# A change to a kernel

A Trainium2 kernel in Tile. Each change is traced through the code before it is run; then its result is given, and at the end why.

## The inputs

From the reference program:

~~~python
kernel_name = 'mk_conv_seq_d2_conv_nchw256_6d8f5b'
~~~

The reference program's inputs, by name, type and shape:

~~~text
x: float32 [4, 256, 64, 64]
L0_conv_wq: float32 [32, 256]
L0_conv_bq: float32 [32]
L0_conv_wk: float32 [32, 256]
L0_conv_bk: float32 [32]
L0_conv_wv: float32 [256, 256]
L0_conv_bv: float32 [256]
L0_conv_gamma: float32 [1]
L1_conv_gn1_w: float32 [256]
L1_conv_gn1_b: float32 [256]
L1_conv_f_w: float32 [96, 256]
L1_conv_f_b: float32 [96]
L1_conv_v_w: float32 [96, 256]
L1_conv_v_b: float32 [96]
L1_conv_proj_w: float32 [256, 96]
L1_conv_proj_b: float32 [256]
L1_conv_sim_alpha: float32 []
L1_conv_sim_beta: float32 []
L1_conv_ls1: float32 [256]
L1_conv_gn2_w: float32 [256]
L1_conv_gn2_b: float32 [256]
L1_conv_mlp_w1: float32 [1024, 256]
L1_conv_mlp_b1: float32 [1024]
L1_conv_mlp_w2: float32 [256, 1024]
L1_conv_mlp_b2: float32 [256]
L1_conv_ls2: float32 [256]
L1_conv_dw_w: float32 [256]
L1_conv_dw_g: float32 [256]
L1_conv_dw_b: float32 [256]
L1_conv_dw_m: float32 [256]
L1_conv_dw_v: float32 [256]
L1_conv_pw_w: float32 [256, 256]
L1_conv_pw_g: float32 [256]
L1_conv_pw_b: float32 [256]
L1_conv_pw_m: float32 [256]
L1_conv_pw_v: float32 [256]
~~~

## The kernel

This version passes the check below. Parts that the changes do not touch are left out, as marked.

~~~python
from contextlib import ExitStack
import concourse.bass as bass
import concourse.tile as tile
from concourse import mybir
from concourse.masks import make_identity
from concourse._compat import with_exitstack
F32 = mybir.dt.float32
AF = mybir.ActivationFunctionType
ALU = mybir.AluOpType
AX = mybir.AxisListType
P = 128
B, C, H, W = 4, 256, 64, 64
N = H * W
KC = C // P
NB = 512
NBLK = N // NB
XT = 1024
D = 32
# ... lines 19 to 25 left out
LEAD, SLOTS = 10, 10
PC = [
    "gn1_w", "gn1_b", "gn2_w", "gn2_b", "ls1", "proj_b", "ls2", "mlp_b2",
# ... lines 29 to 31 left out
NPV = 14
# ... lines 33 to 35 left out
def attention_then_cluster_block(
    ctx: ExitStack,
    tc: tile.TileContext,
    x: bass.AP,
    wqk: bass.AP,
    wv: bass.AP,
    wfv: bass.AP,
    wproj: bass.AP,
    w1: bass.AP,
    w2: bass.AP,
    wpw: bass.AP,
    pc: bass.AP,
    pv: bass.AP,
    bv: bass.AP,
    v_b: bass.AP,
    consts: bass.AP,
    out: bass.AP,
):
    nc = tc.nc
    PSUM = bass.MemoryType.PSUM
    const = ctx.enter_context(tc.tile_pool(name="const", bufs=1))
    big = ctx.enter_context(tc.tile_pool(name="big", bufs=1))
    spool = ctx.enter_context(tc.tile_pool(name="spool", bufs=N // XT + SLOTS))
    swap = ctx.enter_context(tc.tile_pool(name="swap", bufs=1))
    work = ctx.enter_context(tc.tile_pool(name="work", bufs=2))
    small = ctx.enter_context(tc.tile_pool(name="small", bufs=2))
    ps_s = ctx.enter_context(tc.tile_pool(name="ps_s", bufs=2, space=PSUM))
    ps_a = ctx.enter_context(tc.tile_pool(name="ps_a", bufs=1, space=PSUM))
    ps_m = ctx.enter_context(tc.tile_pool(name="ps_m", bufs=2, space=PSUM))
    dram = ctx.enter_context(tc.tile_pool(name="dram", bufs=2, space=bass.MemoryType.DRAM))
    def everywhere(dst, rows, name):
# ... lines 67 to 96 stand in the diff
    nc.gpsimd.memset(pool_w, 0.0)
    nc.sync.dma_start(
        out=pool_w[:, :, :16], in_=consts[:, K_POOL : K_POOL + P].rearrange("p (j s) -> p j s", j=8)
    )
    own_w = {}
    def load_mix(b):
        own_w["mix"] = swap.tile([P, KC, 2, 2 * ED + 32], F32, tag="mix", name=f"mix_{b}")
        for f in range(2):
            nc.sync.dma_start(
                out=own_w["mix"][:, :, f, 16 : 16 + 2 * ED],
                in_=wfv.rearrange("(k p) m -> p k m", p=P),
            )
    load_mix("first")
    fvb = const.tile([P, 2 * ED], F32, name="fvb")
    nc.sync.dma_start(out=fvb[:, ED:], in_=v_b.partition_broadcast(P))
    wproj_s = const.tile([ED + 1, C], F32, name="wproj_s")
    nc.sync.dma_start(out=wproj_s[:ED], in_=wproj)
    ipb = PC.index("proj_b")
    nc.sync.dma_start(out=wproj_s[ED:, :], in_=pc[:, ipb : ipb + 1].rearrange("c o -> o c"))
    wpw_s = loaded("wpw_s", wpw.rearrange("(k p) m -> p k m", p=P), [P, KC, C])
    pw_q = [wpw_s[:, k, h * P : (h + 1) * P] for k in range(KC) for h in range(2)]
    nc.gpsimd.tensor_tensor(pw_q[1], pw_q[1], pw_q[3], ALU.add)
    nc.gpsimd.tensor_scalar(pw_q[3], pw_q[3], -1.0, None, ALU.mult)
    ident = const.tile([P, P], F32, name="ident")
    make_identity(nc, ident)
    ones = const.tile([P, P], F32, name="ones")
    nc.gpsimd.memset(ones, 1.0)
    avg = const.tile([P, P], F32, name="avg")
    nc.gpsimd.memset(avg, 1.0 / P)
# ... lines 126 to 130 left out
    def par(name, k=None):
        i = PC.index(name)
        return pc_s[:, :, i] if k is None else pc_s[:, k, i : i + 1]
    def pvc(name, p=P, off=0):
        i = PV[name] + off
        return pv_s[:p, i : i + 1]
# ... lines 137 to 148 left out
    fb_w = pv_s[:ED, PV["f_b"] : PV["f_b"] + 1].to_broadcast([ED, P])
# ... lines 150 to 158 left out
        _, w_cd, _, w_d = own_w["q"]
        nc.gpsimd.tensor_tensor(w_cd, w_cd, w_d, ALU.add)
        nc.gpsimd.tensor_scalar(w_d, w_d, -1.0, None, ALU.mult)
    def derived():
        for s, e, g, v, m, b_ in (
            (dw_d, dw_e, "dw_g", "dw_v", "dw_m", "dw_b"),
            (pw_s, pw_e, "pw_g", "pw_v", "pw_m", "pw_b"),
        ):
            rsqrt(s, par(v), BN_EPS)
            nc.vector.tensor_tensor(s, s, par(g), ALU.mult)
            nc.vector.tensor_tensor(e, s, par(m), ALU.mult)
            nc.vector.tensor_tensor(e, par(b_), e, ALU.subtract)
        nc.vector.tensor_tensor(dw_d, dw_d, par("dw_w"), ALU.mult)
        nc.vector.tensor_tensor(lsb1, par("ls2"), par("mlp_b2"), ALU.mult)
        nc.vector.tensor_tensor(lsb1, lsb1, dw_d, ALU.mult)
        nc.vector.tensor_tensor(dw_e, dw_e, lsb1, ALU.add)
        nc.vector.tensor_scalar(gbv, gbv, pvc("gamma"), None, ALU.mult)
        nc.vector.tensor_scalar(ab, pv_s[:, PV["alpha"] : PV["alpha"] + 2], 0.5, None, ALU.mult)
        tps = ps_m.tile([P, NB], F32, tag="m", name="wf_p")
        for k in range(KC):
            nc.tensor.transpose(
                tps[:ED, k * P : (k + 1) * P], own_w["mix"][:, k, 0, 16 : 16 + ED], ident
            )
        nc.tensor.matmul(tps[:, C : C + ED], fb_w, ident[:ED, :ED], start=True, stop=True)
        nc.vector.tensor_copy(wf_t, tps[:ED, :C])
        nc.vector.tensor_copy(fvb[:, :ED], tps[:, C : C + ED])
    gab = const.tile([P, 2 * KC], F32, name="gab")
    probe = const.tile([P, 1], F32, name="probe")
    nc.gpsimd.memset(probe, 1.0)
    def table(f):
        nc.scalar.activation(probe, probe, f)
    def group_norm(b, which, stats, fill, meanwhile=lambda: None):
        nm = f"{which}_{b}"
        mv = small.tile([P, 2], F32, tag="mv", name=f"mv_{nm}")
        nc.vector.bn_aggr(mv, stats.rearrange("p i s -> p (i s)"))
# ... lines 194 to 200 stand in the diff
            mv[:, 1:2], dv[:, 0:1], dv[:, 0:1], mv[:, 1:2], ALU.mult, ALU.add
        )
        nc.vector.tensor_scalar(dv[:, 1:2], dv[:, 1:2], -1.0, None, ALU.mult)
        ps2 = ps_a.tile([P, NB], F32, tag="a1", name=f"gnv_{nm}")
        nc.tensor.matmul(ps2[:, 0:1], avg, mv[:, 1:2], start=True, stop=True)
        rstd = small.tile([P, 1], F32, tag="rstd", name=f"rstd_{nm}")
        rsqrt(rstd, ps2[:, 0:1], GN_EPS, meanwhile)
        fill(3 if which == "gn1" else 1)
        if which == "gn2":
            table(AF.Gelu_apprx_tanh)
        ga = small.tile([P, KC], F32, tag="ga", name=f"ga_{nm}")
        gb = small.tile([P, KC], F32, tag="gb", name=f"gb_{nm}")
        nc.vector.tensor_scalar(ga, par(f"{which}_w"), rstd, None, ALU.mult)
        nc.vector.scalar_tensor_tensor(gb, ga, dv[:, 1:2], par(f"{which}_b"), ALU.mult, ALU.add)
        return ga, gb
    def block(tiles, k, nb):
        o = (nb % 2) * NB
        return tiles[nb // 2][:, k, o : o + NB]
    class Parts:
        pass
    def attention(b, xs):
        own = {}
        stats = small.tile([P, 2 * NBLK, 6], F32, tag="stats", name=f"st1_{b}")
        cells = small.tile([P, KC, NBLK, 4], F32, tag="cells", name=f"cells_{b}")
        qs, slots, mxs, accs, tops, rdens, ts = {}, {}, {}, {}, {}, {}, {}
        def k_half(i):
            if i == 0:
                own["k"] = big.tile([P, GRP, P], F32, tag="k", name=f"k_{b}")
            ps = ps_m.tile([P, 2, 2, P], F32, tag="m", name=f"kp_{b}_{i}")
            for t in range(2):
                for k in range(KC):
                    for r in range(RG):
                        nc.tensor.matmul(
                            ps[r * D : (r + 1) * D, t],
                            wqk_s[:, k, 1],
                            xs[2 * i + t][:, k].rearrange("p (g r n) -> p r g n", g=2, r=RG)[:, r],
                            start=(k == 0),
                            stop=(k == KC - 1),
                        )
            nc.scalar.activation(
                own["k"][:, 4 * i : 4 * i + 4, :].rearrange("p (t g) n -> p t g n", t=2),
                ps,
                AF.Identity,
                bias=bqk_s[:, 1:2],
            )
        vps = {}
        def v_half(i):
# ... lines 248 to 251 left out
            o = (i * P) % XT
            for k in range(KC):
                nc.tensor.matmul(
                    vps[0][:, i % 2, :],
                    xs[i * P // XT][:, k, o : o + P],
# ... lines 257 to 265 left out
        def q_four(i):
            ps = ps_m.tile([P, NB], F32, tag="m", name=f"qp_{b}_{i}")
            for k in range(KC):
                for r in range(RG):
                    nc.tensor.matmul(
                        ps[r * D : (r + 1) * D],
                        wqk_s[:, k, 0],
                        block(xs, k, 4 * i + r),
                        start=(k == 0),
                        stop=(k == KC - 1),
                    )
            own["q"] = work.tile([P, NB], F32, tag="q4", bufs=1, name=f"q4_{b}_{i}")
            nc.scalar.activation(own["q"], ps, AF.Identity, bias=bqk_s[:, 0:1])
        def q_block(nb, dma=nc.scalar):
            qs[nb] = work.tile([P, NB], F32, tag="q", name=f"q_{b}_{nb}")
            r = nb % 4
            for g in range(RG):
                dma.dma_start(
                    out=qs[nb][g * D : (g + 1) * D], in_=own["q"][r * D : (r + 1) * D]
                )
        def score(u, hooks=None, later=None):
            nb, g = divmod(u, GRP)
            q_s, k_s = qs[nb], own["k"]
            pool, tag = (swap, "w1") if u % (SLOTS + 1) == SLOTS else (spool, "s")
            s = slots[u] = pool.tile([P, RG, NB], F32, tag=tag, name=f"s_{b}_{u}")
            halves = [
                ps_s.tile([P, 2, NB], F32, tag="s", name=f"sc_{b}_{u}_{h}") for h in range(2)
            ]
            for r in range(RG):
                rows = slice(r * D, (r + 1) * D)
                nc.tensor.matmul(
                    halves[r // 2][:, r % 2, :], k_s[rows, g, :], q_s[rows, :], start=True, stop=True
                )
            if g == 0:
                tops[nb] = work.tile([P, 2, NB], F32, tag="top", bufs=1, name=f"top_{b}_{nb}")
            top = tops[nb]
            if hooks is not None:
                nc.scalar.copy(s[:, 0:2, :], halves[0])
                hooks.append(lambda: nc.scalar.copy(s[:, 2:4, :], halves[1]))
                for h in range(1 if g == 0 else 0, 2):
                    for i in range(2):
                        later.append(
                            lambda h=h, i=i: nc.vector.tensor_tensor(
                                top[:, i], s[:, i] if g == 0 else top[:, i], s[:, 2 * h + i], ALU.max
                            )
                        )
                return
            nc.scalar.copy(s[:, 0:2, :], halves[0])
            if g == 0:
                nc.vector.tensor_tensor(top, halves[1], s[:, 0:2, :], ALU.max)
            else:
                nc.vector.tensor_tensor(top, halves[1], top, ALU.max)
            nc.scalar.copy(s[:, 2:4, :], halves[1])
            if g:
                nc.vector.tensor_tensor(top, halves[0], top, ALU.max)
# ... lines 321 to 323 left out
        def across(nb, tag="w2"):
            top = tops.pop(nb)
# ... lines 326 to 343 left out
        def reduced(src, flipped, low, op):
            nc.vector.transpose(flipped, src)
            nc.vector.tensor_reduce(
                low[:, :16], flipped.rearrange("p (c n) -> p c n", n=D), AX.X, op
            )
            four = low[:D, D : D + 64].rearrange("p (r c) -> p r c", r=4)
            for r in range(4):
                nc.vector.tensor_copy(four[:, r], low[r * D : (r + 1) * D, :16])
            one = low[:D, 3 * D : 4 * D]
            nc.vector.tensor_reduce(
                one[:, :16], low[:D, D : D + 64].rearrange("p (r c) -> p c r", r=4), AX.X, op
            )
            return one
        def rows(one, low, dst, name):
            nc.vector.transpose(low[:D, :D], one)
            everywhere(dst, low[:16, :D], name)
        def highest(nb):
            top = tops.pop(nb)
# ... lines 362 to 401 left out
        def gather(nb):
            acc = accs.pop(nb)
            rdens[nb] = work.tile([P, NB], F32, tag="rden", bufs=1, name=f"rden_{b}_{nb}")
            nc.gpsimd.tensor_tensor(rdens[nb], acc[:, 0], acc[:, 1], ALU.add)
        def clear(nb, av):
            ts[nb] = work.tile([P, KC, NB], F32, tag="t", bufs=1, name=f"t_{b}_{nb}")
            nc.scalar.activation(ts[nb][:, 0], av[0], AF.Identity, scale=pvc("gamma"))
# ... lines 409 to 416 left out
        def add(nb):
            t_s, rden = ts.pop(nb), rdens.pop(nb)
# ... lines 419 to 422 left out
            yb = xs[nb // 2][:, :, o : o + NB]
            nc.gpsimd.tensor_tensor(yb, yb, t_s, ALU.add)
        def seen(nb):
            for c in range(KC):
                nc.vector.bn_stats(stats[:, 2 * nb + c, :], block(xs, c, nb))
        def pooled(nb):
            o = (nb % 2) * NB
            nc.vector.tensor_reduce(
                cells[:, :, nb, :],
                xs[nb // 2][:, :, o : o + NB].rearrange("p k (h a w) -> p k a h w", h=8, a=4),
# ... lines 433 to 435 left out
        units = NBLK * GRP
        half = {}
        def alone():
            k_half(0)
            q_four(0)
            q_block(0, nc.gpsimd)
            q_block(1, nc.gpsimd)
            for i in range(4):
                v_pair(i)
            for u in range(GRP):
                if u == RG - 1:
                    k_half(1)
                hooks, maxima = [], []
                score(u, hooks, maxima)
                for f in hooks + maxima:
# ... lines 451 to 460 left out
            score(GRP)
# ... lines 462 to 465 left out
        at = {(u, 0): u + LEAD for u in range(units - LEAD)}
        if b:
            for i in range(6):
                del at[i, 0]
            at.update({divmod((14 * i + 10) // 5, RG): GRP + i for i in range(8)})
        else:
            for i in range(6):
                del at[i, 0]
            at.update({divmod(3 * i + 2, RG): GRP + 1 + i for i in range(7)})
        def due(u, quarter):
            p = at.get((u, quarter))
            if p is not None:
                score(p)
                if p % GRP == GRP - 1:
                    fold(p // GRP)
        def weighting(ahead, fill, early):
            mb, av = None, None
            biased = {u: (i // KC, i % KC) for i, u in enumerate((3, 4, 5, 6, 20, 28, 36, 44))}
            for u in range(units):
                nb, g = divmod(u, GRP)
                more = nb + 1 < NBLK
                if g == 0:
                    av = [
                        ps_a.tile([P, NB], F32, tag=f"a{c}", name=f"av{c}_{b}_{nb}")
# ... lines 490 to 528 left out
                if u in biased:
                    t, c = biased[u]
                    nc.scalar.activation(
                        xs[t][:, c], xs[t][:, c], AF.Identity, bias=gbv[:, c : c + 1]
                    )
                if u == 2 * GRP + 1:
                    q_four(1)
                if g == 3 and nb + 2 < NBLK:
                    q_block(nb + 2)
                if g == GRP - 1 and more:
                    clear(nb, av)
            nb = NBLK - 1
            table(AF.Sqrt)
            den = ps_m.tile([P, NB], F32, tag="m", name=f"den_{b}_{nb}")
            for j in range(4):
                nc.tensor.matmul(
                    den[j * D : (j + 1) * D, :P],
                    ones[:, :D],
                    rdens[nb][:, j * P : (j + 1) * P],
                    start=True,
                    stop=True,
                )
            fill(2)
            t_s = work.tile([P, KC, NB], F32, tag="t", bufs=1, name=f"t_{b}_{nb}")
            rec = t_s[:, 1, :P]
            nc.vector.reciprocal(rec, den[:, :P])
            inv = ps_m.tile([P, NB], F32, tag="m", name=f"inv_{b}_{nb}")
            for j in range(4):
                nc.tensor.matmul(
                    inv[:, j * P : (j + 1) * P],
                    ident[:, j * D : j * D + 1].to_broadcast([P, P]),
                    rec,
                    start=True,
                    stop=True,
                )
            rden = rdens[nb]
            nc.scalar.copy(rden, inv)
            fill(6)
            for c in range(KC):
                yb = block(xs, c, nb)
                nc.vector.tensor_tensor(t_s[:, c], av[c], rden, ALU.mult)
                nc.vector.scalar_tensor_tensor(
                    yb, t_s[:, c], pvc("gamma"), yb, ALU.mult, ALU.add
                )
            seen(nb)
            return stats, cells, lambda: pooled(nb)
        parts = Parts()
        parts.xs, parts.alone, parts.weighting = xs, alone, weighting
# ... lines 577 to 586 stand in the diff
            rows = cells.rearrange("p k (r two) a -> p k r two a", two=2)
            nc.vector.tensor_tensor(pool, rows[:, :, :, 0], rows[:, :, :, 1], ALU.add)
            nc.vector.tensor_scalar(pool, pool, 1.0 / 256, None, ALU.mult)
        ga, gb = group_norm(b, "gn1", stats, fill, pooling)
        xns, mix = {}, own_w["mix"]
        def norm(nb):
            xns[nb] = xn = work.tile(
                [P, KC, NB], F32, tag=("t", "acc")[nb % 2], bufs=1, name=f"xn1_{b}_{nb}"
            )
            for k in range(KC):
                dst = xn[:, k, :].rearrange("p (f h w) -> p f h w", f=2, h=8)
                src = block(ys, k, nb).rearrange("p (h f w) -> p f h w", h=8, f=2)
                a, s = ga[:, k : k + 1], gb[:, k : k + 1]
                if nb < 2 and k == 0:
                    nc.vector.tensor_scalar(dst, src, a, s, ALU.mult, ALU.add)
                else:
                    nc.scalar.activation(dst, src, AF.Identity, scale=a, bias=s)
        for k in range(KC):
            nc.vector.tensor_scalar(
                pool[:, k], pool[:, k], ga[:, k : k + 1], gb[:, k : k + 1], ALU.mult, ALU.add
            )
        pcen = ps_a.tile([P, NB], F32, tag="a0", name=f"pcen_{b}")
        for k in range(KC):
            nc.tensor.matmul(
                pcen[:ED, :16],
                mix[:, k, 0, 16 : 16 + ED],
                pool[:, k].rearrange("p r a -> p (r a)"),
                start=(k == 0),
                stop=(k == KC - 1),
# ... lines 616 to 641 left out
        fill(1)
        wc = ps_a.tile([P, 4, 64], F32, tag="a1", name=f"wc_{b}")
        lens = ps_a.tile([P, NB], F32, tag="a0", name=f"len_{b}")
# ... lines 645 to 662 left out
        fill(1)
# ... lines 664 to 679 left out
        def similar(f, meanwhile=lambda: None):
# ... lines 681 to 686 left out
            nc.scalar.activation(sg, sg, AF.Tanh, scale=ab[:, 0:1], bias=ab[:, 1:2])
            if f == 0:
                gelu(0)
# ... lines 690 to 707 left out
        def heads(nb):
            fh, o = nb // 4, nb % 4
            f = vf[nb // 2][:, nb % 2, :, :ED]
            (nc.gpsimd if nb < NBLK - 1 else nc.vector).tensor_tensor(f, f, f, ALU.mult)
# ... lines 712 to 717 left out
        for nb in range(NBLK):
            fh, o = nb // 4, nb % 4
            if 1 < nb + 1 < NBLK:
# ... lines 721 to 723 left out
            xn = xns.pop(nb)
            ps = ps_s.tile([P, 2, 2, C], F32, tag="s", name=f"fv_{b}_{nb}")
# ... lines 726 to 752 left out
        agg_p = ps_a.tile([P, NB], F32, tag="a0", name=f"agg_{b}")
# ... lines 754 to 763 left out
        fill(2)
        summed(lambda j, q: pool_w[:, j], True)
        heads(NBLK - 1)
        similar(1, lambda: fill(2))
        gelu(1)
        fill(3)
# ... lines 770 to 775 left out
        cnt_p = ps_a.tile([P, NB], F32, tag="a1", name=f"cnt_{b}")
# ... lines 777 to 791 left out
        def turned(hb):
            tp = ps_s.tile([P, 2, NB], F32, tag="s", name=f"tp_{b}_{hb}")[:, 0, :]
            for j in range(4):
                nc.tensor.transpose(
                    tp[:, j * P : (j + 1) * P],
                    sim[:, 4 * hb + j].rearrange("p q s -> p (q s)"),
                    ident,
                )
            nc.scalar.copy(sim_t[:, hb], tp)
        turned(0)
        aggt = ps_a.tile([P, NB], F32, tag="a1", name=f"aggt_{b}")
        nc.tensor.transpose(aggt[:ED, :P], sums, ident)
        turned(1)
        nc.gpsimd.memset(agg, 0.0)
        nc.gpsimd.memset(agg[ED : ED + 1, :, 16:17], 1.0)
        nc.vector.tensor_tensor(
            agg[:ED, :, :16],
            aggt[:ED, :P].rearrange("p (q s) -> p q s", q=4)[:, :, :16],
            rc[:ED].rearrange("p (q s) -> p q s", q=4),
            ALU.mult,
        )
        gp = ps_a.tile([P, NB], F32, tag="a0", name=f"gp_{b}")
        nc.tensor.matmul(
            gp[:, :C],
            agg[: ED + 1].rearrange("p q s -> p (q s)"),
            wproj_s,
            start=True,
            stop=True,
        )
        g_s = work.tile([P, C], F32, tag="acc", bufs=1, name=f"g_{b}")
        nc.scalar.copy(g_s, gp[:, :C])
        fill(1)
        stats2 = small.tile([P, 2 * NBLK, 6], F32, tag="stats", name=f"st2_{b}")
        pieces = {}
# ... lines 826 to 860 stand in the diff
                        ALU.add,
                    )
                else:
# ... lines 864 to 887 stand in the diff
        ob = out[b].rearrange("(k p) h w -> p k (h w)", p=P)
        held = {}
        def begin():
            held["x"] = spool.tile([P, 2, KC, NB], F32, tag="s", name=f"xl_{b}")
            held["y"] = spool.tile([P, 2, KC, NB], F32, tag="s", name=f"yl_{b}")
            for k in range(KC):
                nc.gpsimd.tensor_copy(held["y"][:, 0, k], y[k])
                nc.scalar.activation(
                    held["x"][:, 0, k],
                    y[k],
                    AF.Identity,
                    scale=gab[:, k : k + 1],
                    bias=gab[:, KC + k : KC + k + 1],
                )
            x = held["x"]
            nc.gpsimd.tensor_tensor(x[:, 1, 0], x[:, 0, 0], x[:, 0, 1], ALU.subtract)
        def hidden(j):
            return held["h", j // 4][:, j % 4]
        def first(j, k):
            if k == 0:
                if j % 4 == 0:
                    held["h", j // 4] = spool.tile([P, 4, NB], F32, tag="s", name=f"hl_{b}_{j}")
                held["p"] = ps_m.tile([P, NB], F32, tag="m", name=f"hlp_{b}_{j}")
            x = held["x"]
            nc.tensor.matmul(
                held["p"],
                own_w["w1"][:, k, j * P : (j + 1) * P],
                x[:, 1, 0] if k and j >= 4 else x[:, 0, k],
                start=(k == 0),
                stop=(k == KC - 1),
            )
            if k:
                nc.scalar.activation(hidden(j), held["p"], AF.Identity, bias=pvc("b1", P, j))
        def gelu(i):
            for j in range(4 * i, 4 * i + 4):
                nc.scalar.activation(hidden(j), hidden(j), AF.Gelu_apprx_tanh)
        def second(j, c):
# ... lines 925 to 933 left out
            if j == HID // P - 1:
                t = work.tile([P, NB], F32, tag=f"w{c}", bufs=1, name=f"tl_{b}_{c}")
                nc.scalar.activation(t, held["a", c], AF.Identity, scale=par("ls2", c))
                nc.gpsimd.tensor_tensor(held["y"][:, 0, c], held["y"][:, 0, c], t, ALU.add)
                nc.scalar.activation(
# ... lines 939 to 941 left out
                    scale=dw_d[:, c : c + 1],
# ... lines 943 to 947 left out
        def last(c, k):
# ... lines 949 to 954 left out
                held["y"][:, 1, 0] if k and c else x[:, 1, k],
                start=(k == 0),
                stop=(k == KC - 1),
            )
            if k:
                nc.scalar.activation(
                    x[:, 0, c],
                    held["p"],
                    AF.Relu,
                    scale=pw_s[:, c : c + 1],
                    bias=pw_e[:, c : c + 1],
                )
                nc.sync.dma_start(out=ob[:, c, nb * NB : (nb + 1) * NB], in_=x[:, 0, c])
        todo = [lambda j=j, k=k: first(j, k) for j in range(8) for k in range(KC)]
        todo += [lambda j=j, c=c: second(j, c) for j in range(8) for c in range(KC)]
        todo += [lambda: None]
        todo += [lambda c=c, k=k: last(c, k) for c in range(KC) for k in range(KC)]
        return begin, todo, gelu
    h_n = HID // P // 2
    def quarters_w2():
        t = own_w["w2"]
        return t[:, :h_n, :P], t[:, h_n:, :P], t[:, :h_n, P:], t[:, h_n:, P:]
    def turn_w2(b, kept):
        a11, _, a21, a22 = quarters_w2()
        w7 = work.tile([P, h_n, P], F32, tag="rden", bufs=1, name=f"w2_7_{b}")
        nc.gpsimd.tensor_tensor(w7, a21, a11, ALU.subtract)
        s1 = work.tile([P, h_n, P], F32, tag="q", name=f"w2_1_{b}") if kept else a21
        nc.gpsimd.tensor_tensor(s1, a21, a22, ALU.subtract)
# ... lines 983 to 989 stand in the diff
        s1_s, s2_s, w7_s = turned
        w_bcd, w_bac, w_abcd = (
            work.tile([P, HID // 2], F32, tag=f"w{i}", bufs=1, name=f"{n}_{b}")
            for i, n in enumerate(("w_bcd", "w_bac", "w_abcd"))
        )
        nc.gpsimd.tensor_tensor(w_abcd, W_CD, W_A, ALU.subtract)
        nc.gpsimd.tensor_tensor(w_bac, w_abcd, W_D, ALU.add)
        nc.gpsimd.tensor_tensor(w_bcd, W_B, w_abcd, ALU.subtract)
        few = swap.tile([P, h_n + 3, P], F32, tag="mix", name=f"w2_3_{b}")
        w3_s, (pw_bcd, pw_bac, pw_abcd) = few[:, :h_n], (few[:, h_n + i] for i in range(3))
        nc.gpsimd.tensor_tensor(w3_s, s2_s, a12_s, ALU.add)
        ga, gb = group_norm(b, "gn2", stats2, fill)
        fill(N)
        ob = out[b].rearrange("(k p) h w -> p k (h w)", p=P)
        pairs = {}
        HB = NB // 2
        def norm(nb, eng):
            pairs[nb] = pr = spool.tile([P, 2, KC, NB], F32, tag="s", name=f"xn2_{b}_{nb}")
            def scaled(k):
                nc.vector.tensor_scalar(
                    pr[:, 0, k, :],
                    block(ys, k, nb),
                    ga[:, k : k + 1],
                    gb[:, k : k + 1],
                    ALU.mult,
                    ALU.add,
                )
            def parts():
                rest = factors(eng, pr[:, 0], pr[:, 1])
                scaled(0)
                if nb == 0:
                    next(rest)
                scaled(1)
                yield
                yield from rest
            rest = parts()
            next(rest)
            return rest
        def quarters(t):
            return t[:, 0, :HB], t[:, 0, HB:], t[:, 1, :HB], t[:, 1, HB:]
        def last(nb, beside, eng):
            zs = pairs.pop(nb)
# ... lines 1032 to 1036 left out
            else:
                two = ps_s.tile([P, 2, NB], F32, tag="s", name=f"pw_{b}_{nb}")
                ps = [two[:, c, :] for c in range(KC)]
            for c in range(KC):
                for k in range(KC):
                    nc.tensor.matmul(
                        ps[c],
                        pw_q[2 * k + c],
                        zs[:, 0, 1] if k and c else zs[:, 1, k],
                        start=(k == 0),
                        stop=(k == KC - 1),
                    )
            for c in range(KC):
                rectified(c, zs[:, 0, c], ps[c])
                leave(nb, c, zs[:, 0, c])
        def rectified(c, o_s, src):
            nc.scalar.activation(
                o_s, src, AF.Relu, scale=pw_s[:, c : c + 1], bias=pw_e[:, c : c + 1]
            )
        def leave(nb, c, o_s):
            nc.sync.dma_start(out=ob[:, c, nb * NB : (nb + 1) * NB], in_=o_s)
        def factors(eng, src, dst):
            e, f, g, h = quarters(src)
            t2, t4, t3, _ = quarters(dst)
            yield eng.tensor_tensor(f, f, e, ALU.subtract)
            yield eng.tensor_tensor(t2, h, f, ALU.subtract)
            yield eng.tensor_tensor(t3, e, t2, ALU.subtract)
            yield eng.tensor_tensor(t4, t2, g, ALU.subtract)
        def left_factors():
            yield nc.gpsimd.tensor_tensor(pw_abcd, pw_q[1], pw_q[0], ALU.subtract)
            yield nc.gpsimd.tensor_tensor(pw_bac, pw_abcd, pw_q[3], ALU.add)
# ... lines 1068 to 1075 stand in the diff
            for i, c in ((0, 0), (1, 0), (1, 1), (0, 1)):
                jj = j + h_n * i
                yield nc.tensor.matmul(
                    acc[c],
                    w2_s[:, jj, c * P : (c + 1) * P],
                    hs[:, i],
                    start=(j == 0 and i == c),
                    stop=(j == h_n - 1 and i != c),
                )
        def second_by_seven(nb, acc, hs, j, own, ahead):
            h1, h2, h3, h4 = quarters(hs)
            one, end = j == 0, j == h_n - 1
            x, y, z, w = acc
            def q(bank, half, a, t, start=False, stop=False):
                return nc.tensor.matmul(
                    bank[:, half * HB : (half + 1) * HB], a[:, j], t, start=start, stop=stop
                )
            if j == 1:
                next(own, None)
            yield q(x, 1, w3_s, h4, one)
            nc.gpsimd.tensor_tensor(h4, h2, h4, ALU.add)
            nc.gpsimd.tensor_tensor(h2, h2, h1, ALU.subtract)
            yield q(x, 0, a12_s, h3, stop=end)
            yield q(y, 0, a11_s, h1, one, end)
            nc.gpsimd.tensor_tensor(h1, h1, h4, ALU.subtract)
            nc.gpsimd.tensor_tensor(h3, h1, h3, ALU.add)
            if end:
                early(nb, acc)
            if j == 1:
# ... lines 1105 to 1113 left out
        def early(nb, acc):
            yb = block(ys, 0, nb)
            nc.scalar.copy(quarters(pairs[nb][:, 1])[0], acc[1][:, :HB])
            nc.vector.scalar_tensor_tensor(yb, acc[0], par("ls2", 0), yb, ALU.mult, ALU.add)
        def first(nb, j, todo, slots, meanwhile=lambda: None):
            hs = work.tile([P, 2, NB], F32, tag=("t", "acc")[j % 2], bufs=1, name=f"hs_{b}_{nb}_{j}")
            def gelu(i, src):
# ... lines 1121 to 1126 left out
            seven(f"{nb}_{j}", ws, pairs[nb][:, 0], pairs[nb][:, 1], quarters(hs), gelu, todo, slots, meanwhile)
            return hs
        def pointwise(nb):
            zs = pairs.pop(nb)
# ... lines 1131 to 1139 left out
        def seven(n, ws, src, sums, dst, act, todo, slots, meanwhile=lambda: None):
# ... lines 1141 to 1144 left out
            def banks(i):
                return ps_s.tile([P, 2, NB], F32, tag="s", name=f"h{i}_{b}_{n}")
            def plus(dst, ps, term):
                nc.vector.tensor_tensor(dst, ps, term, ALU.add)
                if drips:
                    drips.pop(0)()
# ... lines 1151 to 1186 left out
        def finish(nb, acc):
            def relu(c):
                nc.scalar.activation(
                    pairs[nb][:, 1, c, :],
                    block(ys, c, nb),
                    AF.Relu,
                    scale=dw_d[:, c : c + 1],
                    bias=dw_e[:, c : c + 1],
                )
            def scaled(y, term, c):
                nc.vector.scalar_tensor_tensor(y, term, par("ls2", c), y, ALU.mult, ALU.add)
            if len(acc) == KC:
                for c in range(KC):
                    scaled(block(ys, c, nb), acc[c], c)
                    relu(c)
                return
            _, _, z, w = acc
            p7, p5, p6, p4 = (t[:, i * HB : (i + 1) * HB] for t in (z, w) for i in range(2))
            own = pairs[nb][:, 1]
            d1, d2, d3, d4 = quarters(own)
            y0, y1 = block(ys, 0, nb), block(ys, 1, nb)
            nc.vector.tensor_tensor(d4, p6, d1, ALU.add)
            nc.vector.tensor_tensor(d3, p7, d4, ALU.add)
            nc.vector.tensor_tensor(d2, p5, d4, ALU.add)
            scaled(y1[:, HB:], p5, 1)
            scaled(y1[:, :HB], p4, 1)
            drips.append(lambda: scaled(y0, own[:, 0], 0))
            drips.extend([lambda: None] * 3)
            drips.append(
                lambda: scaled(
                    y1.rearrange("p (x n) -> p x n", x=2),
                    d3.unsqueeze(1).to_broadcast([P, 2, HB]),
                    1,
                )
# ... lines 1221 to 1227 stand in the diff
        def rest():
            if maxima:
# ... lines 1230 to 1236 stand in the diff
        for nb in range(blocks):
            end = nb == blocks - 1
            for j in range(4):
                if j > 1:
                    rest()
                pw = (lambda: last(nb - 1, True, nc.gpsimd)) if end and j == 2 else lambda: None
                hs = first(nb, j, todo, slots, pw)
                if j > 1:
                    rest()
                if j == 0:
                    if nb:
                        rectify = finish(nb - 1, acc)
                    acc = [
                        ps_a.tile([P, NB], F32, tag=f"a{c}", name=f"mo{c}_{b}_{nb}")
                        for c in range(KC)
                    ]
                    if not end:
                        acc += [
                            ps_m.tile([P, NB], F32, tag="m", name=f"mo{c}_{b}_{nb}")
                            for c in range(2, 4)
                        ]
                    elif nxt:
                        nc.sync.dma_start(
                            out=a21_s, in_=w2.rearrange("(k p) m -> p k m", p=P)[:, :h_n, P:]
                        )
                        nxt.q_block(1, nc.sync)
                elif j == 1:
                    assert not drips and not hooks
                    if nb:
# ... lines 1266 to 1274 left out
                scored = nxt and (nb, j) in at
                if scored:
                    copies = []
                    nxt.score(at[nb, j], copies, maxima)
                    copies.pop()()
# ... lines 1280 to 1289 left out
        for _ in range(2):
            next(todo)
        if nxt:
            while maxima:
                rest()
            nxt.fold(0)
            nxt.maximum()
        table(AF.Exp)
        for _ in todo:
            pass
        if nxt:
            nxt.first()
        finish(blocks - 1, acc)
        if nxt:
            nxt.exps(0)
        last(blocks - 1, False, nc.vector)
        if blocks < NBLK:
            y = []
            for k in range(KC):
                y.append(work.tile([P, NB], F32, tag=f"w{k}", bufs=1, name=f"y_{b}_{k}"))
                nc.gpsimd.tensor_copy(y[k], block(ys, k, NBLK - 1))
            nc.gpsimd.tensor_copy(gab[:, :KC], ga)
            nc.gpsimd.tensor_copy(gab[:, KC:], gb)
            return late_block(b, y, gab)
    def filler(todo):
        def fill(n):
            for _ in range(min(n, len(todo))):
                todo.pop(0)()
        return fill
    with tc.manual_schedule():
        here = attention(0, xs0)
        here.alone()
        late = None
        for b in range(B):
            xs1, begun = [], []
            nxt = attention(b + 1, xs1) if b + 1 < B else None
            def ahead():
                if nxt and len(xs1) < N // XT:
                    xs1.append(load_x(b + 1, len(xs1)))
                elif late and not begun:
                    begun.append(begin())
            begin, todo, gelu = late or (None, list(nxt.projections) if nxt else [], lambda i: None)
# ... lines 1332 to 1339 stand in the diff
    f = np.float32
    def T(a):
        return np.ascontiguousarray(np.asarray(a).T)
    l0 = {k[len("L0_conv_") :]: np.asarray(v) for k, v in i.items() if k.startswith("L0_conv_")}
    l1 = {k[len("L1_conv_") :]: np.asarray(v) for k, v in i.items() if k.startswith("L1_conv_")}
    wqk = np.zeros((C, 2, P), f)
    pv = np.zeros((P, NPV), f)
    for r in (0, 64):
        wqk[:, 0, r : r + D] = l0["wq"].T
        wqk[:, 1, r : r + D] = l0["wk"].T
        pv[r : r + D, PV["bq"]] = l0["bq"]
        pv[r : r + D, PV["bk"]] = l0["bk"]
        pv[r + D, PV["bk"]] = 1.0
    pv[:, 0:8] = l1["mlp_b1"].reshape(HID // P, P).T
    pv[:ED, PV["f_b"]] = l1["f_b"]
    pv[:, PV["alpha"]] = l1["sim_alpha"]
    pv[:, PV["beta"]] = l1["sim_beta"]
    pv[:, PV["gamma"]] = l0["gamma"][0]
    cst = np.zeros((P, NK), f)
    head = np.arange(ED) // HD
    h4 = (head[:, None] == np.arange(HEADS)[None, :]).astype(f)
    cst[:ED, K_H4 : K_H4 + HEADS] = h4
    cst[:ED, K_H64 : K_H64 + 64] = np.tile(np.repeat(h4, 4, axis=1), (1, 4))
    cst[:ED, K_BD : K_BD + ED] = head[:, None] == head[None, :]
    pw = (np.arange(P) % 32) // 16
    ph = (np.arange(32) % 8) // 4
    m = 2 * ph[None, :] + pw[:, None]
    pool = (m[:, :, None, None] == np.arange(4)) / f(256)
    cst[:, K_POOL : K_POOL + NB] = np.broadcast_to(pool, (P, 32, HEADS, 4)).reshape(P, NB)
    return {
        "x": np.ascontiguousarray(i["x"]),
        "wqk": wqk,
# ... lines 1372 to 1378 left out
        "pv": pv,
# ... lines 1380 to 1383 left out
def kernel(**inputs):
# ... lines 1385 to 1388 left out
    for name, a in _laid_out(inputs).items():
        arrays[f"in_{name}"] = a
        args.append(
            nc.dram_tensor(f"in_{name}", a.shape, mybir.dt.from_np(a.dtype), kind="ExternalInput").ap()
        )
    args.append(nc.dram_tensor("out_0", (B, C, H, W), F32, kind="ExternalOutput").ap())
# ... lines 1395 to 1398 left out
~~~

## The check

Each version is built for the chip and then run in the instruction-level simulator with its race detector on. The run must end, and the outputs must be finite and agree with the reference within bounds. A version can fail by a data race, a semaphore race, a deadlock, NaN or inf, wrong values, a read of memory that it has not written, or a refusal by the build. The simulator fills memory that was never written with NaN and refuses most reads of bytes that still belong to an earlier tile. Tile gives a tile its slot at its first write; tiles of one tag take their slots in the order in which the code first writes them, while other ready work may be reordered; a deadlock over slots is found when the kernel is built.

## Change 1, to the kernel above

~~~diff
--- before.py
+++ after.py
@@ -67,30 +67,31 @@
         d = dram.tile([NB], F32, tag="row", name=f"row_{name}")
         nc.sync.dma_start(out=d.rearrange("(a b) -> a b", b=D), in_=rows)
         nc.sync.dma_start(out=dst, in_=d.partition_broadcast(P))
-    def load_x(b, t):
+    def load_x(b, t, dma=nc.sync):
         xb = x[b].rearrange("(k p) h w -> p k (h w)", p=P)
         xt = spool.tile([P, KC, XT], F32, tag="s", name=f"x_{b}_{t}")
         for k in range(KC):
-            nc.sync.dma_start(out=xt[:, k, :], in_=xb[:, k, t * XT : (t + 1) * XT])
+            dma.dma_start(out=xt[:, k, :], in_=xb[:, k, t * XT : (t + 1) * XT])
         return xt
     def loaded(name, ap, shape):
         t = const.tile(shape, F32, name=name)
         nc.sync.dma_start(out=t, in_=ap)
         return t
+    xs0 = [load_x(0, 0)]
     wqk_s = const.tile([P, KC, 2, D], F32, name="wqk_s")
     for k in range(KC):
-        nc.sync.dma_start(out=wqk_s[:, k], in_=wqk[k * P : (k + 1) * P, :, :D])
-    pv_s = loaded("pv_s", pv, [P, NPV])
+        nc.scalar.dma_start(out=wqk_s[:, k], in_=wqk[k * P : (k + 1) * P, :, :D])
     bqk_s = const.tile([P, 2], F32, name="bqk_s")
+    xs0.append(load_x(0, 1, nc.scalar))
     for r in range(RG):
-        nc.sync.dma_start(
+        nc.scalar.dma_start(
             out=bqk_s[r * D : (r + 1) * D, :], in_=pv[:D, PV["bq"] : PV["bq"] + 2]
         )
-    xs0 = [load_x(0, t) for t in range(2)]
     wv_s = loaded("wv_s", wv.rearrange("(k p) m -> p k m", p=P), [P, KC, C])
     gbv = const.tile([P, KC], F32, name="gbv")
     nc.sync.dma_start(out=gbv, in_=bv.rearrange("(k p) -> p k", p=P))
     xs0 += [load_x(0, t) for t in range(2, N // XT)]
+    pv_s = loaded("pv_s", pv, [P, NPV])
     pc_s = loaded("pc_s", pc.rearrange("(k p) n -> p k n", p=P), [P, KC, len(PC)])
     h64 = loaded("h64", consts[:, K_H64:K_BD], [P, 64])
     pool_w = const.tile([P, 8, 32], F32, name="pool_w")
@@ -194,7 +195,7 @@
         ps1 = ps_a.tile([P, NB], F32, tag="a0", name=f"gnm_{nm}")
         nc.tensor.matmul(ps1[:, 0:1], left, mv[:, 0:1], start=True, stop=True)
         nc.tensor.matmul(ps1[:, 1:2], avg, mv[:, 0:1], start=True, stop=True)
-        fill(1)
+        fill(1 if which == "gn1" else 2)
         dv = small.tile([P, 2], F32, tag="dv", name=f"dv_{nm}")
         nc.vector.tensor_copy(dv, ps1[:, 0:2])
         nc.vector.scalar_tensor_tensor(
@@ -577,10 +578,11 @@
         parts.score, parts.fold, parts.q_block = score, fold, q_block
         parts.maximum, parts.first, parts.exps = maximum, first, exps
         parts.projections = [lambda i=i: v_half(i) for i in range(N // P)]
-        parts.projections[26:26] = [lambda: k_half(0), lambda: q_four(0), lambda: k_half(1)]
+        parts.projections[26:26] = [lambda: k_half(1)]
+        parts.projections[16:16] = [lambda: k_half(0), lambda: q_four(0)]
         return parts
     h64_q = h64[:ED].rearrange("p (q h m) -> p q h m", q=4, h=HEADS)
-    def cluster(b, ys, stats, cells, rest, fill, gelu):
+    def cluster(b, ys, stats, cells, rest, fill, gelu, nxt, maxima):
         pool = small.tile([P, KC, 4, 4], F32, tag="pool", bufs=1, name=f"pool_{b}")
         def pooling():
             rest()
@@ -826,35 +828,24 @@
         def seen(hb, c):
             for q in range(4):
                 nc.vector.bn_stats(stats2[:, 4 * q + 2 * hb + c, :], pieces[hb, c, q])
-        def products(hb, c, qs):
-            if c == 0:
-                two = [
-                    ps_s.tile([P, 2, NB], F32, tag="s", name=f"op_{b}_{hb}_{c}_{f}")
-                    for f in range(2)
-                ]
-                ops = {q: two[q // 2][:, q % 2, :] for q in qs}
-            else:
-                ops = {
-                    q: ps_a.tile([P, NB], F32, tag=f"a{q % 2}", name=f"op_{b}_{hb}_{c}_{q}")
-                    for q in qs
-                }
-            for q in qs:
+        def products(*jobs):
+            for (hb, c, q), bank in jobs:
                 rows = slice(q * 32, (q + 1) * 32)
                 nc.tensor.matmul(
-                    ops[q],
+                    bank,
                     g_s[rows, c * P : (c + 1) * P],
                     sim_t[rows, hb, :],
                     start=True,
                     stop=True,
                 )
-            for q in qs:
+            for (hb, c, q), bank in jobs:
                 y = pieces[hb, c, q] = ys[2 * (q // 2) + hb][:, c, :].rearrange(
                     "p (h f w) -> p f h w", h=16, f=2
                 )[:, q % 2]
                 if c == 0:
                     nc.vector.scalar_tensor_tensor(
                         y,
-                        ops[q].rearrange("p (h w) -> p h w", h=16),
+                        bank.rearrange("p (h w) -> p h w", h=16),
                         par("ls1", c),
                         y,
                         ALU.mult,
@@ -864,24 +855,34 @@
                     add = work.tile(
                         [P, NB], F32, tag=f"w{(4 * hb + q) % 3}", bufs=1, name=f"cl_{b}_{hb}_{q}"
                     )
-                    nc.scalar.activation(add, ops[q], AF.Identity, scale=par("ls1", c))
+                    nc.scalar.activation(add, bank, AF.Identity, scale=par("ls1", c))
                     nc.gpsimd.tensor_tensor(
                         y, add.rearrange("p (h w) -> p h w", h=16), y, ALU.add
                     )
-        products(0, 0, range(4))
-        products(0, 1, (0, 1))
+        def pair(hb, c, q):
+            two = ps_s.tile([P, 2, NB], F32, tag="s", name=f"op_{b}_{hb}_{c}_{q}")
+            return [((hb, c, q + i), two[:, i, :]) for i in range(2)]
+        def single(hb, c, q):
+            return (hb, c, q), ps_a.tile(
+                [P, NB], F32, tag=f"a{q % 2}", name=f"op_{b}_{hb}_{c}_{q}"
+            )
+        products(*pair(0, 0, 0), *pair(0, 0, 2), single(0, 1, 0), single(0, 1, 1))
         seen(0, 0)
         fill(2)
-        products(0, 1, (2, 3))
+        products(single(0, 1, 2), single(0, 1, 3), *pair(1, 0, 0), *pair(1, 0, 2))
         fill(2)
-        products(1, 0, range(4))
-        products(1, 1, (0, 1))
-        fill(2)
-        products(1, 1, (2, 3))
+        products(single(1, 1, 0), single(1, 1, 1), *pair(1, 1, 2))
         seen(0, 1)
         seen(1, 0)
         seen(1, 1)
-        fill(5)
+        if not nxt:
+            fill(4)
+            return stats2
+        nxt.q_block(0, nc.sync)
+        fill(4)
+        copies = []
+        nxt.score(0, copies, maxima)
+        copies.pop()()
         return stats2
     def late_block(b, y, gab):
         nb = NBLK - 1
@@ -983,7 +984,7 @@
         s2 = work.tile([P, h_n, P], F32, tag="q", name=f"w2_2_{b}")
         nc.gpsimd.tensor_tensor(s2, s1, a11, ALU.subtract)
         return s1, s2, w7
-    def mlp(b, ys, stats2, fill, nxt, blocks, turned):
+    def mlp(b, ys, stats2, fill, nxt, blocks, turned, maxima):
         W_A, W_CD, W_B, W_D = own_w["q"]
         w2_s = own_w["w2"]
         a11_s, a12_s, a21_s, a22_s = quarters_w2()
@@ -1068,8 +1069,6 @@
             yield nc.gpsimd.tensor_tensor(pw_bcd, pw_q[2], pw_abcd, ALU.subtract)
         for _ in norm(0, nc.vector):
             pass
-        if nxt:
-            nxt.q_block(0, nc.sync)
         def product(out, w, j, x):
             nc.tensor.matmul(out, w[:, j * P : (j + 1) * P], x, start=True, stop=True)
         def second(nb, acc, hs, j):
@@ -1221,7 +1220,7 @@
             )
             hooks.append(lambda: relu(0))
             return lambda: relu(1)
-        hooks, drips, maxima = [], [], []
+        hooks, drips = [], []
         def hook():
             while hooks:
                 hooks.pop(0)()
@@ -1230,7 +1229,7 @@
                 maxima.pop(0)()
         acc, todo, slots = None, iter(()), (0,) * 4
         own = ahead = iter(())
-        at = {(u, 3): u for u in range(7)} | {(7, 2): 7}
+        at = {(u, 3): u for u in range(1, 7)} | {(7, 2): 7}
         if blocks < NBLK:
             at |= {(6, 1): 6, (6, 2): 7}
             del at[6, 3]
@@ -1332,8 +1331,9 @@
             fill = filler(todo)
             stats, cells, rest = here.weighting(ahead, fill, (lambda: None) if b else derived)
             turned = turn_w2(b, not nxt)
-            stats2 = cluster(b, here.xs, stats, cells, rest, fill, gelu)
-            late = mlp(b, here.xs, stats2, fill, nxt, NBLK - (b == B - 2), turned)
+            maxima = []
+            stats2 = cluster(b, here.xs, stats, cells, rest, fill, gelu, nxt, maxima)
+            late = mlp(b, here.xs, stats2, fill, nxt, NBLK - (b == B - 2), turned, maxima)
             here = nxt
 def _laid_out(i):
     import numpy as np
~~~

### Trace

1. Hunks in order.
 - Load prologue: `load_x` gains a `dma` argument. `xs0[0]` is loaded first on sync. `wqk_s`, `xs0[1]` and `bqk_s` go on the scalar queue. `pv_s` moves below the x loads.
 - `group_norm`: the first `fill` is 2 for gn2.
 - `projections`: `k_half(0)` and `q_four(0)` move to index 16.
 - `cluster`: takes `nxt` and `maxima`. `products` takes (job, bank) pairs, with banks from `ps_s` tag "s" and `ps_a` tags a0/a1. At the end it issues `nxt.q_block(0, nc.sync)`, `fill(4)`, `nxt.score(0, …)` and the second copy.
 - `mlp`: takes `maxima`, loses its `q_block(0)` and its local `maxima`; `at` starts at u = 1.
 - Main loop: creates `maxima` and passes it to both.

2. Prologue. Is anything read before it is loaded? `bqk_s` comes from the DRAM argument `pv[:D, …]`, not from `pv_s`, so moving `pv_s` removes no source. Between the old and new place of `pv_s` stand, besides `bqk_s`, only `wv_s`, `gbv` and x loads, which read DRAM. The first printed use, `fb_w = pv_s[:ED, …]`, is lower down. `xs0` stays in order 0, 1, 2, 3: the list starts with tile 0, appends 1, then adds 2 and 3. DMAs from SP and ACT are both HWDGE and need completion waits, which Tile generates from tile accesses. Plain fp32 copies without cast are legal there.

3. Index arithmetic of `projections`. The list has 32 `v_half` entries. After `[26:26]`, k_half(1) sits at 26; after `[16:16]` gains two entries, the order is v0..v15, k0, q0, v16..v25, k1, v26..v31. So k1 is at index 28. Before, index 26 was k0, 27 q0 and 28 k1: k1 has not moved. Both insertions stand after an even number of `v_half` calls, and `vps[0][:, i % 2, :]` pairs even with odd, so no half-open pair straddles the insertion. At index 16 no v pair holds an "m" slot. `k_half` needs one 2 KiB bank ([P,2,2,128] fp32), as does `q_four`.

4. Are k0 and q0 emitted before `nxt.q_block(0)`, which reads `own["q"]`? Printed fills before it: weighting 2+6 = 8; gn1 1+3 = 12; then 1, 1 gives 14; 2 gives 16; the `similar(1)` callback 2 gives 18; 3 gives 21; 1 gives 22; 2 and 2 give 26. At least 26 entries have been popped, assuming the callback is invoked in the unprinted body of `similar`; without it, 24. Either is above 18. `own["q"]` and `own["k"]` therefore exist. Score 0 has g = 0 and reads `k_s[rows, 0, :]`; `k_half(0)` writes groups 0..3. k1 at index 28 falls in `fill(4)` or later and is not needed for unit 0.

5. Earlier first writes of "k" (big, bufs=1) and "q4" (bufs=1). The previous k was read by the current block's scores, all issued by the end of `weighting`. The previous q4 was read by `q_block` at nb up to 7, also there. Both are before index 16. Whether an unprinted cluster tile shares tag "k" cannot be seen; nothing printed does.

6. Tag "q" in `work`, bufs=2. `turn_w2` with `kept` false takes one slot for s2 (s1 is `a21` itself). The next taker was `q_block(0)` in `mlp` and is now `q_block(0)` in `cluster`; the slot belonged to a q block whose last reader was a score matmul. `q_block(1, nc.sync)` still comes at the last block's j == 0. The printed order s2, q0, q1 is unchanged.

7. `products`, first call: `pair(0,0,0)` and `pair(0,0,2)` take both `ps_s` slots, two banks each; the singles take a0 and a1. Six matmuls write six different banks, so the differing row tiles (`q * 32`) never share a bank. The consumers follow: DVE for c = 0, ACT then Pool for c = 1. The a0 predecessor `gp` was read by `nc.scalar.copy(g_s, gp…)`, and a1's `aggt` by DVE, both earlier.
 Second call: a0/a1 again, after ACT read them, and both pairs after DVE read them.
 Third: singles plus `pair(1,1,2)`. Any PE write waits only on consumers emitted earlier, so no cycle arises. GpSimd reads `add` and `y`, both SBUF, never PSUM.

8. Coverage: jobs (0,0,0..3), (0,1,0..1); (0,1,2..3), (1,0,0..3); (1,1,0..3). That is 16, all distinct. `seen(0, 0)` runs after its four pieces; the other `seen` calls run after all. The `add` tags are w0,w1 | w2,w0 | w1,w2,w0,w1; each reuse comes after the Pool add that read the earlier tile. `single` returns `((hb,c,q), tile)` and `pair` a list of the same form, so unpacking holds; `.rearrange` is applied only to c = 0 slices.

9. Score 0 in `cluster`. `copies` is an empty list, hence not None: the first copy is issued, the hook holds one lambda, and `copies.pop()()` runs it. `later` receives two maxima (h = 1, i = 0, 1): `top[:, i] = max(s[:, i], s[:, 2 + i])`, all SBUF operands. Its two `ps_s` tiles follow pairs whose readers were emitted before, and both are copied out by ACT before `mlp` asks for `ps_s`.

10. Spool slots: bufs = 4 + 10 = 14. At score 0, ys hold 4 and xs1 4. Printed readers of `sim_t` and `vf` stand earlier, so any slots of theirs can be released. Then score 0 and the pairs for blocks 0 and 1 give 11. From (1,3) on, the scores stand where they did before, so the later peak does not grow. Would the early s tile be held with no way to progress? It is read by maxima in `mlp`, and no tile before them needs its slot.

11. Maxima drain. The list made in the main loop goes to both functions, and `rest()` pops from that object. In block 0, `rest()` is called twice for j = 2 and twice for j = 3, enough for two entries even at one pop per call. Score 1 at (1,3) then adds four entries, covered by block 2's four calls. So `top` is initialised by unit 0 before unit 1 reads it.
 `at` with blocks 7: `del at[6, 3]` finds key (6,3), since range(1, 7) includes 6. Score order stays 0..7.

12. The last batch. `nxt` is None, so `cluster` returns after `fill(4)` and neither q_block nor score runs. The late todo has 16+16+1+4 = 37 entries in the same order. Fills up to `gelu(0)` and `gelu(1)` are unchanged; the shift afterwards is only spacing, and `fill(N)` drains the rest. The gn2 `fill(2)` sits between a0's matmuls and their DVE copy. The late accumulators' pool is not printed, but they already stayed open across a0/a1 products.

13. Neighbours on queues. The sync DMAs of q_block wait for q0's ACT output, emitted eight entries earlier; score matmuls on PE wait for those DMAs. ACT's next work needs only PE work emitted before it. Nothing waits forward.

14. Weighing. The riskiest new access is score 0 reading `qs[0]` and `own["k"]` at the end of `cluster`. The insertion at index 16, with at least 24 entries popped, closes it. Remaining doubt lies in unprinted cluster tags. Forecast: the version should pass.

Verdict before the run: it passes the check (chance of passing: 83 in 100).

### Result

The version deadlocked.

~~~text
DeadlockException: Deadlock detected!
Tile tl_2_0_14672 (needed by I-14673, InstActivation from kernel.py::937) is waiting for a slot of tag 'w0' of pool 'work' (bufs=1); all of that tag's slots are held by w_bcd_3_14658.
If the tiles on a line above must be live at the same time, raise bufs= for their tag or give some of them another tag.
  line 1395, in kernel: with tile.TileContext(nc) as tc:
~~~

## Trying a fix

Tile tl_2_0, the late block's `t` of batch 2 in `second(7, 0)`, wants the one w0 slot; w_bcd_3, written by `mlp` of batch 3, holds it. Late `todo`: 16 `first`, then 16 `second`, so c = 0 is entry 31 and c = 1 entry 32. Printed fills before the new ones in `cluster` sum to 22, with the callback of `similar(1)`. The old 2+2+2+5 gave 33; the change's 2+2+4 gives 30. So entry 31 falls in gn2's fill, after `w_bcd`, whose readers, likely in `first` of `mlp`, come later. Tag w1 has the same clash: `w_bac` against entry 32. The repair must pop both entries before `mlp`. Three more in the branch without `nxt` restore 33 and leave score 0's branch alone.

~~~diff
--- before.py
+++ after.py
@@ -877,5 +877,5 @@
         seen(1, 1)
         if not nxt:
-            fill(4)
+            fill(7)
             return stats2
         nxt.q_block(0, nc.sync)
~~~

With `fill(7)` the last batch again pops 33 entries before `mlp`, so the late tiles of w0 and w1 are written and read before `w_bcd` and `w_bac`. The gn2 `fill(2)` then runs `last(0, 0)` and `last(0, 1)`, one entry earlier than before; their accumulator's pool is left out, likely tag m, free by then. A hidden fault in a left-out line is the remaining risk, a modest one since batches 0 to 2 seem to have been scheduled. Chance of passing: 85 in 100.

The patched version passed the check.

The run confirms that three more pops before `mlp` cure the fault for the check; it was not run on a chip. It does not test the guesses about the left-out lines: `w_bcd`'s readers and the accumulator's pool. The count of 22 also assumes that the unprinted body of `similar` calls its callback once and that no left-out line calls `fill`. "The repair must pop both entries before `mlp`" is too strong: a fill inside `mlp` ahead of `w_bac` and `w_bcd` would also precede the clash. "One entry earlier than before" fits `last(0, 1)`; `last(0, 0)` stays in gn2's first fill. The last batch gives up its shorter closing fill.

## Why change 1 failed

The check's text supplies the rule: a tile gets its slot at its first write, and tiles of one tag are first written in code order. With a single slot, a later tile waits for the earlier tile's last reader, so a last reader that cannot run before the waiting write closes a cycle. Before the change, `cluster` popped three more entries, by a `fill(2)` that the change drops and by a closing `fill(5)` in place of `fill(4)`, and these put the late tiles first.

On a chip. The build stops while the instructions are being ordered, so no program exists and nothing reaches a chip.

The trace in hindsight. Step 12 went wrong: "the shift afterwards is only spacing". It recorded the right length of the list, yet assumed that popping fewer entries before `mlp` had no effect. Step 4 had already counted the pops ahead of the final fill; adding `fill(4)` would have shown that the count stops just short of `second(7, 0)`. Under `if j == HID // P - 1:` that entry prints `tag=f"w{c}", bufs=1`, and `mlp` prints `tag=f"w{i}", bufs=1` just before `group_norm(b, "gn2", stats2, fill)`. Both lines were visible.

Step 8 followed tags w0 to w2 only among the `add` tiles, and step 14 weighed `nxt`'s entries, the path on which `late` work is absent, and placed the remaining doubt in unprinted cluster tags, although the clashing tags are printed. Step 13's "Nothing waits forward" is false for the `tl` activation. The raised gn2 fill came too late to make up the difference. The patched version makes it up inside `cluster`.

To carry over. When a change alters `fill` counts, recount for each kind of todo list which entries are popped before each tile that shares a tag with them, above all one with `bufs=1`. An entry that slips past the other tiles' first writes deadlocks if those tiles hold every slot of the tag and their last readers cannot run ahead of it.
